# Semaphore bookkeeping of the far-destination path and of the first scatter of each layer (tensor and vector engines)

A Trainium2 kernel in raw Bass, reviewed for correctness before it was run.

## The reference

~~~python
import numpy as np
import jax
import jax.numpy as jnp
def _softmax(x, axis=-1):
    return jax.nn.softmax(x, axis=axis)
def _gelu(x):
    return jax.nn.gelu(x, approximate=True)
def _silu(x):
    return jax.nn.silu(x)
def _sigmoid(x):
    return jax.nn.sigmoid(x)
def _layernorm(x, axis=-1, eps=1e-05):
    m = jnp.mean(x, axis=axis, keepdims=True)
    v = jnp.var(x, axis=axis, keepdims=True)
    return (x - m) / jnp.sqrt(v + eps)
def _scatter_add(tgt, idx, src, axis=0):
    return tgt.at[idx].add(src)
def _segment_sum(src, seg, n):
    return jax.ops.segment_sum(src, seg, n)
kernel_name = 'mk_gnn_preln_d2_gnn_r8_002305'
def setup_inputs(seed: int=0):
    np.random.seed(seed)
    _w = jnp.asarray
    def _rec_inputs():
        import jax
        import jax.numpy as jnp
        _gk = jax.random.key(seed)
        x = -0.0005121 + 1.001 * jax.random.normal(jax.random.fold_in(_gk, 1), (12500, 32), jnp.float32)
        src = jax.random.randint(jax.random.fold_in(_gk, 2), (200000,), 0, 12500, jnp.int32)
        dst = jax.random.randint(jax.random.fold_in(_gk, 3), (200000,), 0, 12500, jnp.int32)
        _o = jnp.argsort(dst, stable=True)
        src = src[_o]
        dst = dst[_o]
        edge_attr_32 = 0.000216709 + 1.00012 * jax.random.normal(jax.random.fold_in(_gk, 12), (200000, 32), jnp.float32)
        edge_attr_4 = 0.000714719 + 1.00021 * jax.random.normal(jax.random.fold_in(_gk, 13), (200000, 4), jnp.float32)
        return (x, src, dst, edge_attr_32, edge_attr_4)
    x, src, dst, edge_attr_32, edge_attr_4 = _rec_inputs()
    def _L0_gnn_setup():
        import jax, jax.numpy as jnp
        import numpy as np
        MUL = 8
        N_NODES = 12500
        N_EDGES = 100000
        EDGE_DIM = 32
        MLP_DIM = 64
        W_NUMEL = 4 * MUL * MUL
        ALPHA = 0.25
        C110 = 1.0 / np.sqrt(3.0)
        SI_SCALE = 1.0 / np.sqrt(MUL)
        key = jax.random.key(seed)
        ks = jax.random.split(key, 10)
        node_attr = jax.random.normal(ks[0], (N_NODES, 4 * MUL), dtype=jnp.float32)
        edge_index = jax.random.randint(ks[1], (2, N_EDGES), 0, N_NODES, dtype=jnp.int64)
        edge_sh = jax.random.normal(ks[2], (N_EDGES, 4), dtype=jnp.float32)
        edge_feat = jax.random.normal(ks[3], (N_EDGES, EDGE_DIM), dtype=jnp.float32)
        W1 = jax.random.normal(ks[4], (EDGE_DIM, MLP_DIM), dtype=jnp.float32) / np.sqrt(EDGE_DIM)
        b1 = jnp.zeros((MLP_DIM,), dtype=jnp.float32)
        W2 = jax.random.normal(ks[5], (MLP_DIM, W_NUMEL), dtype=jnp.float32) / np.sqrt(MLP_DIM)
        b2 = jnp.zeros((W_NUMEL,), dtype=jnp.float32)
        si_w0 = jax.random.normal(ks[6], (MUL, MUL), dtype=jnp.float32)
        si_w1 = jax.random.normal(ks[7], (MUL, MUL), dtype=jnp.float32)
        return {'node_attr': node_attr, 'edge_index': edge_index, 'edge_sh': edge_sh, 'edge_feat': edge_feat, 'W1': W1, 'b1': b1, 'W2': W2, 'b2': b2, 'si_w0': si_w0, 'si_w1': si_w1}
    _L0_gnn_all = _L0_gnn_setup()
    _L0_gnn_in = {k: v for k, v in _L0_gnn_all.items() if k in ('W1', 'b1', 'W2', 'b2', 'si_w0', 'si_w1')}
    del _L0_gnn_all
    def _L1_gnn_setup():
        import jax, jax.numpy as jnp
        import numpy as np
        N_NODES = 12500
        N_EDGES = 200000
        D_FEAT = 32
        key = jax.random.key(seed)
        k_feat, k_src, k_dst = jax.random.split(key, 3)
        feat = jax.random.normal(k_feat, (N_NODES, D_FEAT), dtype=jnp.float32)
        eps = jnp.zeros((1,), dtype=jnp.float32)
        edge_src = jax.random.randint(k_src, (N_EDGES,), 0, N_NODES, dtype=jnp.int32)
        edge_dst = jax.random.randint(k_dst, (N_EDGES,), 0, N_NODES, dtype=jnp.int32)
        return {'feat': feat, 'eps': eps, 'edge_src': edge_src, 'edge_dst': edge_dst}
    _L1_gnn_all = _L1_gnn_setup()
    _L1_gnn_in = {k: v for k, v in _L1_gnn_all.items() if k in ('eps',)}
    del _L1_gnn_all
    return {'x': x, 'src': src, 'dst': dst, 'edge_attr_32': edge_attr_32, 'edge_attr_4': edge_attr_4, 'L0_gnn_W1': _L0_gnn_in['W1'], 'L0_gnn_b1': _L0_gnn_in['b1'], 'L0_gnn_W2': _L0_gnn_in['W2'], 'L0_gnn_b2': _L0_gnn_in['b2'], 'L0_gnn_si_w0': _L0_gnn_in['si_w0'], 'L0_gnn_si_w1': _L0_gnn_in['si_w1'], 'L1_gnn_eps': _L1_gnn_in['eps']}
def reference(x, src, dst, edge_attr_32, edge_attr_4, L0_gnn_W1, L0_gnn_b1, L0_gnn_W2, L0_gnn_b2, L0_gnn_si_w0, L0_gnn_si_w1, L1_gnn_eps):
    import jax
    import jax.numpy as jnp
    def _L0_gnn_ref(node_attr, edge_index, edge_sh, edge_feat, W1, b1, W2, b2, si_w0, si_w1):
        import jax, jax.numpy as jnp
        import numpy as np
        MUL = 8
        N_NODES = 12500
        N_EDGES = 100000
        EDGE_DIM = 32
        MLP_DIM = 64
        W_NUMEL = 4 * MUL * MUL
        ALPHA = 0.25
        C110 = 1.0 / np.sqrt(3.0)
        SI_SCALE = 1.0 / np.sqrt(MUL)
        n = node_attr.shape[0]
        e = edge_sh.shape[0]
        h = jax.nn.relu(edge_feat @ W1 + b1)
        w = (h @ W2 + b2).reshape(e, 4, MUL, MUL)
        w_000, w_011, w_101, w_110 = (w[:, 0], w[:, 1], w[:, 2], w[:, 3])
        s = node_attr[:, :MUL]
        v = node_attr[:, MUL:].reshape(n, MUL, 3)
        src, dst = (edge_index[0], edge_index[1])
        s_e = s[src]
        v_e = v[src]
        sh0 = edge_sh[:, 0]
        sh1 = edge_sh[:, 1:4]
        m0 = ALPHA * (jnp.einsum('ei,eio->eo', s_e * sh0[:, None], w_000) + C110 * jnp.einsum('eim,em,eio->eo', v_e, sh1, w_110))
        m1 = ALPHA * (jnp.einsum('ei,em,eio->eom', s_e, sh1, w_011) + jnp.einsum('eim,eio->eom', v_e * sh0[:, None, None], w_101))
        out0 = jax.ops.segment_sum(m0, dst, num_segments=n)
        out1 = jax.ops.segment_sum(m1.reshape(e, MUL * 3), dst, num_segments=n).reshape(n, MUL, 3)
        out0 = out0 + SI_SCALE * (s @ si_w0)
        out1 = out1 + SI_SCALE * jnp.einsum('nim,io->nom', v, si_w1)
        return jnp.concatenate([out0, out1.reshape(n, MUL * 3)], axis=-1)
    def _L1_gnn_ref(feat, eps, edge_src, edge_dst):
        import jax, jax.numpy as jnp
        import numpy as np
        N_NODES = 12500
        N_EDGES = 200000
        D_FEAT = 32
        neigh = jax.ops.segment_sum(feat[edge_src], edge_dst, num_segments=feat.shape[0])
        return (1.0 + eps) * feat + neigh
    edge_index = jnp.stack([src, dst])
    h = jnp.maximum(_layernorm(x, axis=-1), 0.0)
    x = x + _L0_gnn_ref(h, edge_index, edge_attr_4, edge_attr_32, L0_gnn_W1, L0_gnn_b1, L0_gnn_W2, L0_gnn_b2, L0_gnn_si_w0, L0_gnn_si_w1)
    h = jnp.maximum(_layernorm(x, axis=-1), 0.0)
    x = x + _L1_gnn_ref(h, L1_gnn_eps, src, dst)
    return x
_drawn_inputs = setup_inputs
def setup_inputs(seed=0):
    import zlib
    import numpy as np
    out = dict(_drawn_inputs(seed))
    spreads = {'L0_gnn_b1': (0.0, 0.1), 'L0_gnn_b2': (0.0, 0.1)}
    factors = {}
    for name, (base, spread) in spreads.items():
        noise = np.random.default_rng([zlib.crc32(name.encode()), seed]).standard_normal(out[name].shape)
        drawn = base * np.exp(spread * noise) if base else spread * noise
        out[name] = jnp.asarray(drawn.astype(out[name].dtype))
    for name, factor in factors.items():
        out[name] = (out[name] * factor).astype(out[name].dtype)
    return out
~~~

## The kernel before

This version passed the check below.

~~~python
from contextlib import ExitStack
import numpy as np
import concourse.bass as bass
from concourse import mybir
from concourse.alu_op_type import AluOpType as ALU
F32 = mybir.dt.float32
I32 = mybir.dt.int32
ACT = mybir.ActivationFunctionType
AX = mybir.AxisListType
P = 128
N_NODES, D = 12500, 32
N_EDGES, D_EDGE, D_MLP, MUL = 200000, 32, 64, 8
SLOTS = -(-N_NODES // P)
NODES = SLOTS * P
TILES = 8
GROUP = TILES * P
QUAD = TILES // 2 * P
GROUPS = 2 * -(-N_EDGES // (2 * GROUP))
EDGES = GROUPS * GROUP
PAIRS = GROUPS // 2
WIN = P
W_NUMEL = 4 * MUL * MUL
ALPHA = 0.25
C110 = 1.0 / float(np.sqrt(3.0))
SI_SCALE = 1.0 / float(np.sqrt(MUL))
EPS = 1e-5
CHUNK = 16
CHUNKS = -(-SLOTS // CHUNK)
def build(nc, x, src, dst_groups, dst_tiles, edge_t, sh, w1, b1, w2, b2, si0, si1, eps, out):
    table_1 = nc.dram_tensor("table_1", (NODES, D), F32).ap()
    table_2 = nc.dram_tensor("table_2", (NODES, D), F32).ap()
    group_table = nc.dram_tensor("group_table", (GROUPS * 2,), I32).ap()
    ctx = ExitStack()
    with ctx:
        def sb(name, shape, dt=F32):
            return ctx.enter_context(nc.sbuf_tensor(name, shape, dt))
        def ps(name, shape):
            return ctx.enter_context(nc.psum_tensor(name, shape, F32))
        def sem(name):
            return ctx.enter_context(nc.semaphore(name))
        x_nm = sb("x_nm", [P, SLOTS, D])
        h_nm = sb("h_nm", [P, SLOTS, D])
        scratch = sb("scratch", [P, SLOTS, D])
        stat = sb("stat", [P, 4, SLOTS])
        eps_ln = sb("eps_ln", [P, 1])
        eps_gin = sb("eps_gin", [P, 1])
        one_plus_eps = sb("one_plus_eps", [P, 1])
        iota_i = sb("iota_i", [P, P], I32)
        iota = sb("iota", [P, P])
        identity = sb("identity", [P, P])
        w1_sb = sb("w1_sb", [D_EDGE, D_MLP])
        b1_sb = sb("b1_sb", [D_MLP, 1])
        w2_sb = sb("w2_sb", [D_MLP + 1, W_NUMEL])
        si_sb = sb("si_sb", [P, P])
        h_t = sb("h_t", [P, 2, P])
        dst_g = sb("dst_g", [PAIRS, 2, GROUP], I32)
        lo_hi = sb("lo_hi", [PAIRS, 2, 2])
        base_flag = sb("base_flag", [PAIRS, 2, 2], I32)
        table = sb("table", [P, GROUPS, 2], I32)
        flags = sb("flags", [1, GROUPS])
        ones_row = sb("ones_row", [1, GROUPS])
        far_upto = sb("far_upto", [1, GROUPS])
        past = sb("past", [PAIRS, 2])
        far_rounds = sb("far_rounds", [1, GROUPS], I32)
        dst_i = sb("dst_i", [P, GROUPS * TILES], I32)
        dst_loc = sb("dst_loc", [P, GROUPS * TILES])
        idx = [sb(f"idx{j}", [P, TILES], I32) for j in range(2)]
        z = [sb(f"z{j}", [P, TILES, D]) for j in range(2)]
        sh_sb = [sb(f"sh{j}", [P, TILES, 4]) for j in range(2)]
        edge_sb = [sb(f"edge{j}", [D_EDGE, GROUP]) for j in range(2)]
        hid = [sb(f"hid{q}", [D_MLP + 1, QUAD]) for q in range(2)]
        onehot = [sb(f"onehot{j}", [P, TILES, WIN]) for j in range(2)]
        msg = [sb(f"msg{j}", [P, TILES, D]) for j in range(2)]
        u = sb("u", [P, TILES, 2 * MUL])
        v_sh = sb("v_sh", [P, TILES, MUL, 3])
        prod_a = [sb(f"prod_a{q}", [P, 4, MUL, 2 * MUL]) for q in range(2)]
        prod_bc = [sb(f"prod_bc{q}", [P, 4, 4, MUL, MUL]) for q in range(2)]
        sums = sb("sums", [P, TILES, 4, MUL])
        p_sh = sb("p_sh", [P, TILES, 3, MUL])
        far = sb("far", [P, TILES])
        onehot_far = sb("onehot_far", [P, TILES, WIN])
        rows_of = [slice(k * D, (k + 1) * D) for k in range(2)]
        acc_sb = sb("acc_sb", [2 * D, NODES + WIN])
        acc = [acc_sb[rows_of[k], :] for k in range(2)]
        hid_ps = [ps(f"hid_ps{q}", [P, QUAD]) for q in range(2)]
        w_ps = [ps(f"w_ps{q}", [P, 4, W_NUMEL]) for q in range(2)]
        win_ps = ps("win_ps", [P, 512])[:, 0:WIN]
        far_ps = ps("far_ps", [P, 512])[:, 0:WIN]
        s_x = sem("s_x")
        s_weights = sem("s_weights")
        s_dst = sem("s_dst")
        s_group_out = sem("s_group_out")
        s_group_in = sem("s_group_in")
        s_si = sem("s_si")
        s_iota = sem("s_iota")
        s_iota_f = sem("s_iota_f")
        s_ident = sem("s_ident")
        s_zero = sem("s_zero")
        s_ones = sem("s_ones")
        s_lo_hi = sem("s_lo_hi")
        s_past = sem("s_past")
        s_w2 = sem("s_w2")
        s_inv = sem("s_inv")
        s_flags = sem("s_flags")
        s_eps = sem("s_eps")
        s_base = sem("s_base")
        s_tables = sem("s_tables")
        s_ln = sem("s_ln")
        s_sq = sem("s_sq")
        s_std = sem("s_std")
        s_h = sem("s_h")
        s_table = [sem("s_table1"), sem("s_table2")]
        s_ht = sem("s_ht")
        s_ht_sb = sem("s_ht_sb")
        s_si_mm = sem("s_si_mm")
        s_x1 = sem("s_x1")
        s_nm = [sem("s_nm1"), sem("s_nm2")]
        s_nm_add = [sem("s_nm_add1"), sem("s_nm_add2")]
        s_x3 = sem("s_x3")
        s_out = sem("s_out")
        s_idx = [[sem(f"s_idx{k}{j}") for j in range(2)] for k in range(2)]
        s_z = [[sem(f"s_z{k}{j}") for j in range(2)] for k in range(2)]
        s_sh = [sem(f"s_sh{j}") for j in range(2)]
        s_edge = [sem(f"s_edge{j}") for j in range(2)]
        s_hid_mm = sem("s_hid_mm")
        s_hid = sem("s_hid")
        s_w_mm = sem("s_w_mm")
        s_onehot = [sem(f"s_onehot{k}") for k in range(2)]
        s_vsh = sem("s_vsh")
        s_u = sem("s_u")
        s_prod_bc = sem("s_prod_bc")
        s_prod = sem("s_prod")
        s_sum_bc = sem("s_sum_bc")
        s_sum_a = sem("s_sum_a")
        s_q = sem("s_q")
        s_msg = sem("s_msg")
        s_win = [sem(f"s_win{k}") for k in range(2)]
        s_acc = [sem(f"s_acc{k}") for k in range(2)]
        s_started = sem("s_started")
        s_far_done = sem("s_far_done")
        s_far_dst = [sem(f"s_far_dst{k}") for k in range(2)]
        s_far_onehot = [sem(f"s_far_onehot{k}") for k in range(2)]
        s_far_win = [sem(f"s_far_win{k}") for k in range(2)]
        s_far_acc = [sem(f"s_far_acc{k}") for k in range(2)]
        block = ctx.enter_context(nc.Block())
        @block.sync
        def _(sp):
            sp.dma_start(x_nm[:, :, :], x).then_inc(s_x, 16)
            sp.dma_start(eps_gin[:, :], eps.to_broadcast([P, 1])).then_inc(s_weights, 16)
            sp.dma_start(w1_sb[:, :], w1).then_inc(s_weights, 16)
            sp.dma_start(b1_sb[:, :], b1).then_inc(s_weights, 16)
            sp.dma_start(w2_sb[0:D_MLP, :], w2).then_inc(s_weights, 16)
            sp.dma_start(w2_sb[D_MLP:D_MLP + 1, :], b2).then_inc(s_weights, 16)
            sp.dma_start(dst_g[:, :, :], dst_groups).then_inc(s_dst, 16)
            sp.dma_start(dst_i[:, :], dst_tiles).then_inc(s_dst, 16)
            sp.wait_ge(s_zero, 1)
            for b in range(P // MUL):
                sp.dma_start(si_sb[b * MUL:(b + 1) * MUL, b * MUL:(b + 1) * MUL],
                             si0 if b % 4 == 0 else si1).then_inc(s_si, 16)
            def loads(g, i, j, first):
                if not first:
                    sp.wait_ge(s_z[0][j], 16 * TILES * i)
                sp.dma_start(idx[j][:, :], src[g, :, :]).then_inc(s_idx[0][j], 16)
                if not first:
                    sp.wait_ge(s_hid_mm, 2 * g - 2)
                sp.dma_start(edge_sb[j][:, :], edge_t[g, :, :]).then_inc(s_edge[j], 16)
                if not first:
                    sp.wait_ge(s_msg, g - 1)
                sp.dma_start(sh_sb[j][:, :, :], sh[g, :, :, :]).then_inc(s_sh[j], 16)
            for j in range(2):
                loads(j, 0, j, True)
            sp.wait_ge(s_h, 1)
            sp.dma_start(table_1.rearrange("(p s) d -> p s d", s=SLOTS), h_nm[:, :, :])\
              .then_inc(s_table[0], 16)
            sp.wait_ge(s_base, 2)
            sp.dma_start(group_table.rearrange("(p n) -> p n", n=4),
                         base_flag[:, :, :].rearrange("p a b -> p (a b)")).then_inc(s_group_out, 16)
            sp.wait_ge(s_group_out, 16)
            sp.dma_start(table[:, :, :].rearrange("p a b -> p (a b)"),
                         group_table.partition_broadcast(P)).then_inc(s_group_in, 16)
            with sp.Fori(1, PAIRS) as i:
                for j in range(2):
                    loads(2 * i + j, i, j, False)
            for j in range(2):
                sp.wait_ge(s_z[0][j], 16 * TILES * PAIRS)
                sp.dma_start(idx[j][:, :], src[j, :, :]).then_inc(s_idx[1][j], 16)
            sp.wait_ge(s_h, 2)
            sp.dma_start(table_2.rearrange("(p s) d -> p s d", s=SLOTS), h_nm[:, :, :])\
              .then_inc(s_table[1], 16)
            with sp.Fori(1, PAIRS) as i:
                for j in range(2):
                    sp.wait_ge(s_z[1][j], 16 * TILES * i)
                    sp.dma_start(idx[j][:, :], src[2 * i + j, :, :]).then_inc(s_idx[1][j], 16)
            for c in range(CHUNKS):
                a, b = c * CHUNK, min((c + 1) * CHUNK, SLOTS)
                sp.wait_ge(s_nm_add[1], c + 1)
                sp.dma_start(out[:, a:b, :], x_nm[:, a:b, :]).then_inc(s_out, 16)
            sp.wait_ge(s_out, 16 * CHUNKS)
        @block.gpsimd
        def _(pool):
            pool.iota(iota_i[:, :], pattern=[[1, P]], base=0, channel_multiplier=0).then_inc(s_iota, 1)
            pool.memset(identity[:, :], 0.0).then_inc(s_ident, 1)
            pool.memset(si_sb[:, :], 0.0).then_inc(s_zero, 1)
            pool.wait_ge(s_ident, 1)
            pool.affine_select(out=identity[:, :], in_=identity[:, :], compare_op=ALU.not_equal,
                               fill=1.0, base=0, pattern=[[-1, P]], channel_multiplier=1)\
                .then_inc(s_ident, 1)
            pool.memset(acc_sb[:, :], 0.0).then_inc(s_zero, 1)
            def gather(k, table_dram, i, j):
                pool.wait_ge(s_idx[k][j], 16 * (i + 1))
                pool.sem_inc(s_started, 1)
                for t in range(TILES):
                    pool.indirect_dma_start(
                        out=z[j][:, t, :], out_offset=None, in_=table_dram,
                        in_offset=bass.IndirectOffsetOnAxis(ap=idx[j][:, t:t + 1], axis=0),
                    ).then_inc(s_z[k][j], 16)
            pool.wait_ge(s_table[0], 16)
            for j in range(2):
                gather(0, table_1, 0, j)
            with pool.Fori(1, PAIRS) as i:
                for j in range(2):
                    pool.wait_ge(s_prod, 2 * (2 * i + j) - 2)
                    gather(0, table_1, i, j)
            pool.wait_ge(s_table[1], 16)
            for j in range(2):
                gather(1, table_2, 0, j)
            with pool.Fori(1, PAIRS) as i:
                for j in range(2):
                    pool.wait_ge(s_win[1], 2 * i + j - 1)
                    gather(1, table_2, i, j)
        @block.scalar
        def _(act):
            def norm(k):
                act.wait_ge(s_ln, 3 * k + 2)
                act.activation(scratch[:, :, :], h_nm[:, :, :], ACT.Square).then_inc(s_sq, 1)
                act.wait_ge(s_ln, 3 * k + 3)
                act.wait_ge(s_eps, 1)
                act.activation(stat[:, 2, :], stat[:, 1, :], ACT.Sqrt, bias=eps_ln[:, :],
                               scale=1.0 / D).then_inc(s_std, 1)
            norm(0)
            for n in range(-(-SLOTS // 4)):
                rows = min(4, SLOTS - 4 * n) * D
                act.wait_ge(s_ht, n + 1)
                if n >= 2:
                    act.wait_ge(s_si_mm, n - 1)
                act.activation(h_t[0:rows, n % 2, :], hid_ps[n % 2][0:rows, 0:P], ACT.Copy,
                               scale=SI_SCALE).then_inc(s_ht_sb, 1)
            act.wait_ge(s_weights, 80)
            act.wait_ge(s_ones, 2)
            def hidden(g, first):
                for q in range(2):
                    act.wait_ge(s_hid_mm, 2 * g + q + 1)
                    if not first:
                        act.wait_ge(s_w_mm, 2 * g + q - 1)
                    act.activation(hid[q][0:D_MLP, :], hid_ps[q][0:D_MLP, :], ACT.Relu,
                                   bias=b1_sb[:, :]).then_inc(s_hid, 1)
            hidden(0, True)
            hidden(1, False)
            with act.Fori(1, PAIRS) as i:
                for j in range(2):
                    hidden(2 * i + j, False)
            norm(1)
        @block.tensor
        def _(pe):
            def scatter(k, gg, j, rows):
                flag = pe.value_load(table[0:1, gg, 1:2], min_val=0, max_val=1)
                with pe.If(flag):
                    done = pe.value_load(far_rounds[0:1, bass.ds(gg, 1)], min_val=0, max_val=GROUPS * SLOTS)
                    with pe.Fori(0, SLOTS) as w:
                        pe.wait_ge(s_far_onehot[k], done + w + 1)
                        pe.wait_ge(s_far_acc[k], done + w)
                        for t in range(TILES):
                            mm = pe.matmul(far_ps[rows_of[k], :], rows[:, t, :], onehot_far[:, t, :],
                                           start=(t == 0), stop=(t == TILES - 1))
                        mm.then_inc(s_far_win[k], 1)
                pe.wait_ge(s_acc[k], gg)
                for t in range(TILES):
                    mm = pe.matmul(win_ps[rows_of[k], :], rows[:, t, :], onehot[j][:, t, :],
                                   start=(t == 0), stop=(t == TILES - 1))
                mm.then_inc(s_win[k], 1)
            def to_node_major(k):
                for c in range(CHUNKS):
                    if c >= 2:
                        pe.wait_ge(s_nm_add[k], c - 1)
                    nm = w_ps[c % 2][:, 0:2, :].rearrange("p a (s d) -> p (a s) d", d=D)
                    for s in range(c * CHUNK, min((c + 1) * CHUNK, SLOTS)):
                        mm = pe.matmul(nm[:, s % CHUNK, :], acc[k][:, s:NODES:SLOTS],
                                       identity[rows_of[k], rows_of[k]], start=True, stop=True)
                    mm.then_inc(s_nm[k], 1)
            pe.wait_ge(s_ident, 2)
            pe.wait_ge(s_h, 1)
            pe.wait_ge(s_si, 16 * (P // MUL))
            n_fours = -(-SLOTS // 4)
            def self_product(n):
                rows = min(4, SLOTS - 4 * n) * D
                c = n // 4
                nm = w_ps[c % 2][:, 0:2, :].rearrange("p a d -> p (a d)")
                pe.wait_ge(s_ht_sb, n + 1)
                if n % 4 == 0 and c >= 2:
                    pe.wait_ge(s_x1, c - 1)
                pe.matmul(nm[:, (n % 4) * P:(n % 4) * P + rows], h_t[0:rows, n % 2, :],
                          si_sb[0:rows, 0:rows], start=True, stop=True).then_inc(s_si_mm, 1)
            for n in range(n_fours):
                rows = min(4, SLOTS - 4 * n) * D
                if n >= 2:
                    pe.wait_ge(s_ht_sb, n - 1)
                pe.transpose(hid_ps[n % 2][0:rows, 0:P],
                             h_nm[:, 4 * n:4 * n + rows // D, :].rearrange("p s d -> p (s d)"),
                             identity[:, :]).then_inc(s_ht, 1)
                if n >= 1:
                    self_product(n - 1)
            self_product(n_fours - 1)
            pe.wait_ge(s_w2, 3)
            pe.wait_ge(s_weights, 80)
            def weights(g, i, j, first):
                pe.wait_ge(s_edge[j], 16 * (i + 1))
                for q in range(2):
                    if first:
                        pe.wait_ge(s_ht_sb, n_fours)
                    else:
                        pe.wait_ge(s_hid, 2 * g + q - 1)
                    pe.matmul(hid_ps[q][0:D_MLP, :], w1_sb[:, :],
                              edge_sb[j][:, q * QUAD:(q + 1) * QUAD],
                              start=True, stop=True).then_inc(s_hid_mm, 1)
                for q in range(2):
                    pe.wait_ge(s_hid, 2 * g + q + 1)
                    if first:
                        pe.wait_ge(s_x1, CHUNKS)
                    else:
                        pe.wait_ge(s_prod, 2 * g + q - 1)
                    for t in range(4):
                        mm = pe.matmul(w_ps[q][:, t, :], hid[q][:, t * P:(t + 1) * P], w2_sb[:, :],
                                       start=True, stop=True)
                    mm.then_inc(s_w_mm, 1)
            pe.wait_ge(s_tables, 2)
            weights(0, 0, 0, True)
            weights(1, 0, 1, False)
            pe.wait_ge(s_msg, 1)
            scatter(0, 0, 0, msg[0])
            with pe.Fori(1, PAIRS) as i:
                for j in range(2):
                    g = 2 * i + j
                    weights(g, i, j, False)
                    pe.wait_ge(s_msg, g)
                    scatter(0, g - 1, 1 - j, msg[1 - j])
            pe.wait_ge(s_msg, GROUPS)
            scatter(0, GROUPS - 1, 1, msg[1])
            pe.wait_ge(s_acc[0], GROUPS)
            to_node_major(0)
            def neighbours(g, i, j):
                pe.wait_ge(s_z[1][j], 16 * TILES * (i + 1))
                pe.wait_ge(s_onehot[1], g + 1)
                scatter(1, g, j, z[j])
            for j in range(2):
                neighbours(j, 0, j)
            with pe.Fori(1, PAIRS) as i:
                for j in range(2):
                    neighbours(2 * i + j, i, j)
            pe.wait_ge(s_acc[1], GROUPS)
            to_node_major(1)
        @block.vector
        def _(dve):
            def norm(k):
                dve.tensor_reduce(stat[:, 0, :], x_nm[:, :, :], AX.X, ALU.add).then_inc(s_ln, 1)
                dve.wait_ge(s_ln, 3 * k + 1)
                dve.scalar_tensor_tensor(
                    out=h_nm[:, :, :], in0=stat[:, 0, :].unsqueeze(2).broadcast_to([P, SLOTS, D]),
                    scalar=-1.0 / D, in1=x_nm[:, :, :], op0=ALU.mult, op1=ALU.add).then_inc(s_ln, 1)
                dve.wait_ge(s_sq, k + 1)
                dve.tensor_reduce(stat[:, 1, :], scratch[:, :, :], AX.X, ALU.add).then_inc(s_ln, 1)
                dve.wait_ge(s_std, k + 1)
                dve.reciprocal(stat[:, 3, :], stat[:, 2, :]).then_inc(s_inv, 1)
                dve.wait_ge(s_inv, k + 1)
                dve.scalar_tensor_tensor(
                    out=h_nm[:, :, :], in0=h_nm[:, :, :], scalar=0.0,
                    in1=stat[:, 3, :].unsqueeze(2).broadcast_to([P, SLOTS, D]),
                    op0=ALU.max, op1=ALU.mult).then_inc(s_h, 1)
            dve.memset(eps_ln[:, :], EPS).then_inc(s_eps, 1)
            dve.memset(ones_row[:, :], 1.0).then_inc(s_eps, 1)
            for q in range(2):
                dve.memset(hid[q][D_MLP:D_MLP + 1, :], 1.0).then_inc(s_ones, 1)
            dve.wait_ge(s_x, 16)
            norm(0)
            dve.wait_ge(s_dst, 32)
            dve.tensor_reduce(lo_hi[:, :, 0], dst_g[:, :, :], AX.X, ALU.min).then_inc(s_lo_hi, 1)
            dve.tensor_reduce(lo_hi[:, :, 1], dst_g[:, :, :], AX.X, ALU.max).then_inc(s_lo_hi, 1)
            dve.wait_ge(s_lo_hi, 2)
            dve.scalar_tensor_tensor(out=past[:, :], in0=lo_hi[:, :, 1], scalar=float(-WIN),
                                     in1=lo_hi[:, :, 0], op0=ALU.add, op1=ALU.subtract)\
               .then_inc(s_past, 1)
            dve.tensor_copy(base_flag[:, :, 0], lo_hi[:, :, 0]).then_inc(s_base, 1)
            dve.wait_ge(s_past, 1)
            dve.tensor_scalar(base_flag[:, :, 1], past[:, :], 0.0, None, ALU.is_ge).then_inc(s_base, 1)
            dve.wait_ge(s_weights, 80)
            part_a = w2_sb[:, 0:2 * MUL * MUL].rearrange("k (o i) -> k o i", i=2 * MUL)
            dve.tensor_scalar(part_a[:, :, MUL:], part_a[:, :, MUL:], ALPHA * C110, None, ALU.mult)\
               .then_inc(s_w2, 1)
            dve.tensor_scalar(part_a[:, :, 0:MUL], part_a[:, :, 0:MUL], ALPHA, None, ALU.mult)\
               .then_inc(s_w2, 1)
            dve.tensor_scalar(w2_sb[:, 2 * MUL * MUL:], w2_sb[:, 2 * MUL * MUL:], ALPHA, None, ALU.mult)\
               .then_inc(s_w2, 1)
            dve.tensor_scalar(one_plus_eps[:, :], eps_gin[:, :], 1.0, None, ALU.add).then_inc(s_eps, 1)
            dve.wait_ge(s_iota, 1)
            dve.tensor_copy(iota[:, :], iota_i[:, :]).then_inc(s_iota_f, 1)
            dve.wait_ge(s_group_in, 16)
            dve.tensor_tensor(dst_loc[:, :].rearrange("p (g t) -> p g t", t=TILES),
                              dst_i[:, :].rearrange("p (g t) -> p g t", t=TILES),
                              table[:, :, 0:1].broadcast_to([P, GROUPS, TILES]), ALU.subtract)\
               .then_inc(s_tables, 1)
            dve.tensor_scalar(flags[:, :], table[0:1, :, 1], float(SLOTS), None, ALU.mult)\
               .then_inc(s_flags, 1)
            dve.wait_ge(s_flags, 1)
            dve.wait_ge(s_eps, 2)
            dve.tensor_tensor_scan(far_upto[:, :], ones_row[:, :], flags[:, :], 0.0, ALU.mult, ALU.add)\
               .then_inc(s_flags, 1)
            dve.wait_ge(s_flags, 2)
            dve.tensor_tensor(far_rounds[:, :], far_upto[:, :], flags[:, :], ALU.subtract)\
               .then_inc(s_tables, 1)
            for c in range(CHUNKS):
                a, b = c * CHUNK, min((c + 1) * CHUNK, SLOTS)
                dve.wait_ge(s_si_mm, min(4 * (c + 1), -(-SLOTS // 4)))
                nm = w_ps[c % 2][:, 0:2, :].rearrange("p a (s d) -> p (a s) d", d=D)
                dve.tensor_tensor(x_nm[:, a:b, :], x_nm[:, a:b, :], nm[:, 0:b - a, :], ALU.add)\
                   .then_inc(s_x1, 1)
            dve.wait_ge(s_tables, 2)
            dve.wait_ge(s_iota_f, 1)
            dve.wait_ge(s_zero, 2)
            def one_hot(k, g, j):
                dve.tensor_tensor(
                    onehot[j][:, :, :], iota[:, :].unsqueeze(1).broadcast_to([P, TILES, WIN]),
                    dst_loc[:, bass.ds(g * TILES, TILES)].unsqueeze(2).broadcast_to([P, TILES, WIN]),
                    ALU.is_equal).then_inc(s_onehot[k], 1)
            def accumulate(k, gg, j, first):
                if not first:
                    dve.wait_ge(s_acc[k], gg)
                flag = dve.value_load(table[0:1, gg, 1:2], min_val=0, max_val=1)
                with dve.If(flag):
                    done = dve.value_load(far_rounds[0:1, bass.ds(gg, 1)], min_val=0, max_val=GROUPS * SLOTS)
                    at = bass.ds(gg * TILES, TILES)
                    dve.tensor_scalar(far[:, :], dst_loc[:, at], float(WIN), None, ALU.is_ge)\
                       .then_inc(s_far_dst[k], 1)
                    dve.drain()
                    dve.scalar_tensor_tensor(out=far[:, :], in0=dst_i[:, at], scalar=1.0,
                                             in1=far[:, :], op0=ALU.add, op1=ALU.mult)
                    dve.drain()
                    dve.tensor_scalar(far[:, :], far[:, :], -1.0, None, ALU.add)
                    with dve.Fori(0, SLOTS) as w:
                        dve.drain()
                        dve.wait_ge(s_far_win[k], done + w)
                        dve.tensor_tensor(
                            onehot_far[:, :, :], iota[:, :].unsqueeze(1).broadcast_to([P, TILES, WIN]),
                            far[:, :].unsqueeze(2).broadcast_to([P, TILES, WIN]),
                            ALU.is_equal).then_inc(s_far_onehot[k], 1)
                        dve.drain()
                        dve.tensor_scalar(far[:, :], far[:, :], float(-WIN), None, ALU.add)
                        dve.wait_ge(s_far_win[k], done + w + 1)
                        window = acc[k][:, bass.ds(w * WIN, WIN)]
                        dve.tensor_tensor(window, window, far_ps[rows_of[k], :], ALU.add)\
                           .then_inc(s_far_acc[k], 1)
                    dve.wait_ge(s_far_acc[k], done + SLOTS)
                    dve.sem_inc(s_far_done, 1)
                dve.wait_ge(s_win[k], gg + 1)
                base = dve.value_load(table[0:1, gg, 0:1], min_val=0, max_val=NODES - 1)
                window = acc[k][:, bass.ds(base, WIN)]
                dve.tensor_tensor(window, window, win_ps[rows_of[k], :], ALU.add).then_inc(s_acc[k], 1)
            def messages(g, i, j, first):
                m, zz, s = msg[j], z[j], sh_sb[j]
                if not isinstance(g, int):
                    dve.wait_ge(s_win[0], g - 1)
                one_hot(0, g, j)
                dve.wait_ge(s_z[0][j], 16 * TILES * (i + 1))
                dve.wait_ge(s_sh[j], 16 * (i + 1))
                if not first:
                    dve.wait_ge(s_u, 2 * g)
                    dve.wait_ge(s_prod, 2 * g)
                dve.tensor_tensor(
                    v_sh[:, :, :, :].rearrange("p t i m -> p t m i"),
                    zz[:, :, MUL:].rearrange("p t (m i) -> p t m i", m=3),
                    s[:, :, 1:4].unsqueeze(3).broadcast_to([P, TILES, 3, MUL]), ALU.mult)\
                   .then_inc(s_vsh, 1)
                dve.tensor_tensor(u[:, :, 0:MUL], zz[:, :, 0:MUL],
                                  s[:, :, 0:1].broadcast_to([P, TILES, MUL]), ALU.mult)\
                   .then_inc(s_u, 1)
                dve.wait_ge(s_vsh, g + 1)
                dve.tensor_reduce(u[:, :, MUL:], v_sh[:, :, :, :], AX.X, ALU.add).then_inc(s_u, 1)
                for q in range(2):
                    ts = slice(4 * q, 4 * q + 4)
                    w = w_ps[q]
                    dve.wait_ge(s_w_mm, 2 * g + q + 1)
                    if not first:
                        dve.wait_ge(s_sum_bc, 2 * g + q - 1)
                    dve.tensor_tensor(
                        prod_bc[q][:, :, 0, :, :],
                        w[:, :, 128:192].rearrange("p t (o i) -> p t o i", i=MUL),
                        zz[:, ts, 0:MUL].unsqueeze(2).broadcast_to([P, 4, MUL, MUL]), ALU.mult)\
                       .then_inc(s_prod_bc, 1)
                    for c in range(3):
                        dve.tensor_tensor(
                            prod_bc[q][:, :, 1 + c, :, :],
                            w[:, :, 192:256].rearrange("p t (o i) -> p t o i", i=MUL),
                            zz[:, ts, MUL * (1 + c):MUL * (2 + c)].unsqueeze(2)
                            .broadcast_to([P, 4, MUL, MUL]), ALU.mult).then_inc(s_prod_bc, 1)
                    dve.wait_ge(s_u, 2 * g + 2)
                    if not first:
                        dve.wait_ge(s_sum_a, 2 * g + q - 1)
                    dve.tensor_tensor(
                        prod_a[q][:, :, :, :],
                        w[:, :, 0:128].rearrange("p t (o i) -> p t o i", i=2 * MUL),
                        u[:, ts, :].unsqueeze(2).broadcast_to([P, 4, MUL, 2 * MUL]), ALU.mult)\
                       .then_inc(s_prod, 1)
                if not first:
                    dve.wait_ge(s_q, 2 * g)
                for q in range(2):
                    ts = slice(4 * q, 4 * q + 4)
                    dve.wait_ge(s_prod_bc, 8 * g + 4 * q + 4)
                    dve.tensor_reduce(sums[:, ts, :, :].rearrange("p t c o -> p (t c o)"),
                                      prod_bc[q][:, :, :, :, :].rearrange("p t c o i -> p (t c o) i"),
                                      AX.X, ALU.add).then_inc(s_sum_bc, 1)
                    dve.wait_ge(s_prod, 2 * g + q + 1)
                    dve.tensor_reduce(m[:, ts, 0:MUL], prod_a[q][:, :, :, :], AX.X, ALU.add)\
                       .then_inc(s_sum_a, 1)
                dve.wait_ge(s_sum_bc, 2 * g + 2)
                dve.tensor_tensor(
                    m[:, :, MUL:].rearrange("p t (m o) -> p t m o", m=3), sums[:, :, 1:4, :],
                    s[:, :, 0:1].unsqueeze(3).broadcast_to([P, TILES, 3, MUL]), ALU.mult)\
                   .then_inc(s_q, 1)
                if not first:
                    dve.wait_ge(s_msg, g)
                dve.tensor_tensor(
                    p_sh[:, :, :, :], sums[:, :, 0:1, :].broadcast_to([P, TILES, 3, MUL]),
                    s[:, :, 1:4].unsqueeze(3).broadcast_to([P, TILES, 3, MUL]), ALU.mult)\
                   .then_inc(s_q, 1)
                dve.wait_ge(s_q, 2 * g + 2)
                dve.wait_ge(s_sum_a, 2 * g + 2)
                dve.tensor_tensor(
                    m[:, :, MUL:], m[:, :, MUL:], p_sh[:, :, :, :].rearrange("p t m o -> p t (m o)"),
                    ALU.add).then_inc(s_msg, 1)
            messages(0, 0, 0, True)
            messages(1, 0, 1, False)
            accumulate(0, 0, 0, True)
            with dve.Fori(1, PAIRS) as i:
                for j in range(2):
                    g = 2 * i + j
                    messages(g, i, j, False)
                    accumulate(0, g - 1, 1 - j, False)
            accumulate(0, GROUPS - 1, 1, False)
            def add_chunks(k):
                for c in range(CHUNKS):
                    a, b = c * CHUNK, min((c + 1) * CHUNK, SLOTS)
                    dve.wait_ge(s_nm[k], c + 1)
                    nm = w_ps[c % 2][:, 0:2, :].rearrange("p a (s d) -> p (a s) d", d=D)
                    dve.tensor_tensor(x_nm[:, a:b, :], x_nm[:, a:b, :], nm[:, 0:b - a, :], ALU.add)\
                       .then_inc(s_nm_add[k], 1)
            add_chunks(0)
            dve.wait_ge(s_nm_add[0], CHUNKS)
            norm(1)
            dve.wait_ge(s_h, 2)
            dve.wait_ge(s_eps, 3)
            dve.scalar_tensor_tensor(out=x_nm[:, :, :], in0=h_nm[:, :, :], scalar=one_plus_eps[:, :],
                                     in1=x_nm[:, :, :], op0=ALU.mult, op1=ALU.add).then_inc(s_x3, 1)
            one_hot(1, 0, 0)
            one_hot(1, 1, 1)
            accumulate(1, 0, 0, True)
            with dve.Fori(1, PAIRS) as i:
                for j in range(2):
                    g = 2 * i + j
                    dve.wait_ge(s_win[1], g - 1)
                    one_hot(1, g, j)
                    accumulate(1, g - 1, 1 - j, False)
            accumulate(1, GROUPS - 1, 1, False)
            dve.wait_ge(s_x3, 1)
            add_chunks(1)
FEATURES = np.concatenate([np.arange(MUL), MUL + np.arange(3 * MUL).reshape(MUL, 3).T.ravel()])
def weight_order():
    cols = np.arange(W_NUMEL).reshape(4, MUL, MUL)
    w_000, w_011, w_101, w_110 = (c.T for c in cols)
    return np.concatenate([np.concatenate([w_000, w_110], axis=1).ravel(), w_011.ravel(), w_101.ravel()])
def kernel(x, src, dst, edge_attr_32, edge_attr_4, L0_gnn_W1, L0_gnn_b1, L0_gnn_W2, L0_gnn_b2,
           L0_gnn_si_w0, L0_gnn_si_w1, L1_gnn_eps):
    import concourse.bacc as bacc
    from concourse.bass_utils import run_bass_kernel_spmd
    def padded(a, n, value=0):
        a = np.asarray(a)
        out = np.full((n,) + a.shape[1:], value, a.dtype)
        out[:a.shape[0]] = a
        return out
    order = weight_order()
    dst_p = padded(dst, EDGES, NODES - 1)
    arrays = {
        "x": padded(x, NODES)[:, FEATURES].reshape(P, SLOTS, D),
        "src": padded(src, EDGES).reshape(GROUPS, P, TILES),
        "dst_groups": dst_p.reshape(PAIRS, 2, GROUP),
        "dst_tiles": dst_p.reshape(GROUPS, P, TILES).transpose(1, 0, 2).reshape(P, GROUPS * TILES),
        "edge_t": padded(edge_attr_32, EDGES).reshape(GROUPS, P, TILES, D_EDGE)
        .transpose(0, 3, 2, 1).reshape(GROUPS, D_EDGE, GROUP),
        "sh": padded(edge_attr_4, EDGES).reshape(GROUPS, P, TILES, 4),
        "w1": np.asarray(L0_gnn_W1),
        "b1": np.asarray(L0_gnn_b1).reshape(D_MLP, 1),
        "w2": np.asarray(L0_gnn_W2)[:, order],
        "b2": np.asarray(L0_gnn_b2)[order].reshape(1, W_NUMEL),
        "si0": np.asarray(L0_gnn_si_w0),
        "si1": np.asarray(L0_gnn_si_w1),
        "eps": np.asarray(L1_gnn_eps).reshape(1, 1),
    }
    nc = bacc.Bacc("TRN2", target_bir_lowering=False, num_devices=1)
    args, ins = [], {}
    for name, a in arrays.items():
        a = np.ascontiguousarray(a)
        ins[f"in_{name}"] = a
        args.append(nc.dram_tensor(f"in_{name}", a.shape, mybir.dt.from_np(a.dtype),
                                   kind="ExternalInput").ap())
    args.append(nc.dram_tensor("out_nodes", (P, SLOTS, D), F32, kind="ExternalOutput").ap())
    build(nc, *args)
    r = run_bass_kernel_spmd(nc, [ins], core_ids=[0])
    got = r.results[0]["out_nodes"].reshape(NODES, D)[:N_NODES]
    back = np.empty(D, np.int64)
    back[FEATURES] = np.arange(D)
    return np.ascontiguousarray(got[:, back])
~~~

## The change

The far path hands one PSUM buffer, `far_ps`, and one mask, `onehot_far`, back and forth between the tensor and vector engines. The change gives `s_far_acc` and `s_far_win` one initial credit each from the vector engine and raises every wait on them by one, so no round waits for the value zero. The scatter of group 0 also drops its wait for zero accumulations, since nothing has used the window before it. Data flow and arithmetic are meant to stay the same.

~~~diff
--- before.py
+++ after.py
@@ -267,14 +267,15 @@
                 with pe.If(flag):
                     done = pe.value_load(far_rounds[0:1, bass.ds(gg, 1)], min_val=0, max_val=GROUPS * SLOTS)
                     with pe.Fori(0, SLOTS) as w:
                         pe.wait_ge(s_far_onehot[k], done + w + 1)
-                        pe.wait_ge(s_far_acc[k], done + w)
+                        pe.wait_ge(s_far_acc[k], done + w + 1)
                         for t in range(TILES):
                             mm = pe.matmul(far_ps[rows_of[k], :], rows[:, t, :], onehot_far[:, t, :],
                                            start=(t == 0), stop=(t == TILES - 1))
                         mm.then_inc(s_far_win[k], 1)
-                pe.wait_ge(s_acc[k], gg)
+                if not (isinstance(gg, int) and gg == 0):
+                    pe.wait_ge(s_acc[k], gg)
                 for t in range(TILES):
                     mm = pe.matmul(win_ps[rows_of[k], :], rows[:, t, :], onehot[j][:, t, :],
                                    start=(t == 0), stop=(t == TILES - 1))
                 mm.then_inc(s_win[k], 1)
@@ -374,8 +375,11 @@
                 dve.scalar_tensor_tensor(
                     out=h_nm[:, :, :], in0=h_nm[:, :, :], scalar=0.0,
                     in1=stat[:, 3, :].unsqueeze(2).broadcast_to([P, SLOTS, D]),
                     op0=ALU.max, op1=ALU.mult).then_inc(s_h, 1)
+            for k in range(2):
+                dve.sem_inc(s_far_acc[k], 1)
+                dve.sem_inc(s_far_win[k], 1)
             dve.memset(eps_ln[:, :], EPS).then_inc(s_eps, 1)
             dve.memset(ones_row[:, :], 1.0).then_inc(s_eps, 1)
             for q in range(2):
                 dve.memset(hid[q][D_MLP:D_MLP + 1, :], 1.0).then_inc(s_ones, 1)
@@ -445,20 +449,20 @@
                     dve.drain()
                     dve.tensor_scalar(far[:, :], far[:, :], -1.0, None, ALU.add)
                     with dve.Fori(0, SLOTS) as w:
                         dve.drain()
-                        dve.wait_ge(s_far_win[k], done + w)
+                        dve.wait_ge(s_far_win[k], done + w + 1)
                         dve.tensor_tensor(
                             onehot_far[:, :, :], iota[:, :].unsqueeze(1).broadcast_to([P, TILES, WIN]),
                             far[:, :].unsqueeze(2).broadcast_to([P, TILES, WIN]),
                             ALU.is_equal).then_inc(s_far_onehot[k], 1)
                         dve.drain()
                         dve.tensor_scalar(far[:, :], far[:, :], float(-WIN), None, ALU.add)
-                        dve.wait_ge(s_far_win[k], done + w + 1)
+                        dve.wait_ge(s_far_win[k], done + w + 2)
                         window = acc[k][:, bass.ds(w * WIN, WIN)]
                         dve.tensor_tensor(window, window, far_ps[rows_of[k], :], ALU.add)\
                            .then_inc(s_far_acc[k], 1)
-                    dve.wait_ge(s_far_acc[k], done + SLOTS)
+                    dve.wait_ge(s_far_acc[k], done + SLOTS + 1)
                     dve.sem_inc(s_far_done, 1)
                 dve.wait_ge(s_win[k], gg + 1)
                 base = dve.value_load(table[0:1, gg, 0:1], min_val=0, max_val=NODES - 1)
                 window = acc[k][:, bass.ds(base, WIN)]
~~~

## The check

The check is the build for the chip, then a run in the instruction-level simulator with its race detector on. The run must end, and the outputs must be finite and agree with the reference within bounds. The ways it can end:

A. it passes
B. a data race: two accesses to the same memory (SBUF, PSUM or DRAM) that nothing orders, a PSUM bank conflict among them
C. a semaphore race: a wait that different increments can meet, or an increment or clear that is not ordered with a wait and can change what the wait sees
D. deadlock or hang: instructions wait on each other for ever, whether the build finds the cycle, the simulator stops, or the run times out
E. NaN or inf turns up in an output or on the way
F. wrong values: finite, but they differ from the reference by more than the check allows
G. a read of memory that was never written or still holds another tile's data, or an access out of bounds
H. the build refuses the kernel: no space, an operand or instruction that the hardware rules do not allow, or a check of the builder such as low-precision accumulation
I. the chip stops the program with an error

## The review, before the run

**Credits against waits in the far path.** `s_far_acc[k]` and `s_far_win[k]` now start at 1 through `dve.sem_inc`. Take a flagged group with `done` = 98·m earlier rounds, at round w.
- The vector engine waits `s_far_win >= done + w + 1`. The value is 1 + done + w once all earlier rounds' matmuls have finished. It then writes `onehot_far`, which brings `s_far_onehot` to done + w + 1.
- The tensor engine waits for that value and for `s_far_acc >= done + w + 1`, which is the credit plus done + w additions. Its last matmul brings `s_far_win` to done + w + 2.
- The vector engine waits `done + w + 2`, adds `far_ps` into `acc`, and brings `s_far_acc` to done + w + 2.
- After w = 97 the total is done + 99, and the closing wait is `done + SLOTS + 1` = done + 99.

All five waits are shifted consistently and none was left behind. `s_far_onehot` received no credit and its wait is unchanged. At most 196·98 rounds give values near 19,300, barely above the old maximum.

**Two incrementing engines on `s_far_win`.** This is the place that deserves the least trust: the vector engine adds the credit and the tensor engine adds the rest. The first tensor-engine increment needs `s_far_onehot >= 1`. That increment comes from a vector instruction placed after the credit and after the wait for 1. The credit therefore precedes every matmul increment, and the wait for 1 cannot be met by a matmul. The wait for 2 needs both. `s_far_acc` is incremented by the vector engine alone.

**`sem_inc` as a sequencer operation.** The Trainium skill, "PSUM — Partial Sum Buffer", warns that an increment on a sequencer-only instruction does not signal completion of earlier engine work. Here the credit stands for an empty buffer and no data, and it is issued before any vector instruction. Real completions still ride on `mm.then_inc` and on the final `tensor_tensor`.

**Does the far path run?** The destinations are sorted, and 1024 edges at 16 per node span about 64 nodes, with a deviation of a few nodes. The flag needs a span of at least 128. Padding (704 edges with node 12543) sits only in group 195, whose lowest node is near 12480, a span near 63. All flags should be 0, so both `If` bodies are skipped. Only the four `sem_inc` calls and the dropped wait execute.

**The dropped wait.** `if not (isinstance(gg, int) and gg == 0)` removes only `wait_ge(s_acc[k], 0)`, which ordered nothing.
- In layer 0 the first scatter still waits `s_msg >= 1`, which covers `msg[0]` and the earlier `onehot[0]`. `win_ps` has had no user.
- In layer 1, `neighbours(0, 0, 0)` waits on `s_z[1][0]` and `s_onehot[1]`. It writes partitions 32–63 of `win_ps`, and layer 0's reads ended behind `pe.wait_ge(s_acc[0], GROUPS)`.
- `gg` = 1 in the layer 1 prologue is an int but not 0, so its wait stays. Loop expressions such as `g - 1` are not ints, so they wait too.
- On the vector side, `accumulate(k, 0, 0, True)` still waits `s_win[k] >= 1`.

**Build.** `dve.sem_inc` was already used on `s_far_done`. The wait expressions keep the same form with other constants, so register use should not grow. No tile, bank or shape changes.

**End state.** Four semaphores finish at 1 with no executed wait on them. `s_started` is already left incremented and never waited on, so a leftover count is accepted.

**Numerics and memory.** No operand, access pattern or order of additions changes. Gathers, messages, norms and output chunks are as in the version that passed.

Remaining doubt: a detector that rejects any semaphore incremented from two engines, even in a branch not taken.

A 92%, B 1%, C 3%, D 1.5%, E 0.3%, F 0.7%, G 0.3%, H 1%, I 0.2%.

Forecast: A

## The result

The version passed the check.

## Which parts matter

Each of these was run through the same check:

- the change without its part at lines 271 to 271 (from `pe.wait_ge(s_far_acc[k], done + w)`) of the kernel before: passed the check
- the change without its part at lines 276 to 276 (from `pe.wait_ge(s_acc[k], gg)`) of the kernel before: passed the check
- the change without its part at lines 378 to 378 (from `dve.memset(eps_ln[:, :], EPS).then_inc(s_eps, 1)`) of the kernel before: passed the check

## Why

**What the runs show about the far path.** The third run decides most. Without the part at line 378 the four `dve.sem_inc` credits are gone, while the raised waits remain.

In code order, the vector engine would first wait at `dve.wait_ge(s_far_win[k], done + w + 1)`. With `done` = 0 and w = 0 that asks for 1. Only `mm.then_inc(s_far_win[k], 1)` could supply it. The tensor engine reaches those matmuls only after `pe.wait_ge(s_far_onehot[k], done + w + 1)`, and that count is raised by the vector instruction behind the blocked wait. One flagged group would therefore hang.

That run passed, so no group in the check's inputs was flagged and neither far-path `If` body ran. This fits sorted destinations: 1024 edges over about 64 nodes, against the 128 that `float(-WIN)` and `ALU.is_ge` require. The padding group spans about 63.

**What the check exercised.** Of the change, only two things executed: four increments on semaphores that no executed wait reads, and the first scatter of each layer without its wait.

The dropped wait was `pe.wait_ge(s_acc[k], gg)` with `gg` = 0. A counter that starts at 0 already meets it, so it ordered nothing. The second run, with the wait kept, passed as well. What does order the first scatter:
- Layer 0 waits `pe.wait_ge(s_msg, 1)`, and `win_ps` has no earlier user.
- Layer 1 waits on `s_z[1][0]` and `s_onehot[1]`. The readers of layer 0's window finished before `pe.wait_ge(s_acc[0], GROUPS)`, and layer 1 writes other partitions through `rows_of[1]`.
- `accumulate` reads the window only after `dve.wait_ge(s_win[k], gg + 1)`.

The guard is narrow: `isinstance(gg, int) and gg == 0`. A slip to `isinstance(gg, int)` alone would also have dropped the wait for `gg` = 1 in layer 1's prologue. The matmuls could then overwrite `win_ps` before the first addition had read it. That is not run.

**The far path by reading.** With the credit, round w goes as follows:
1. The vector engine passes at 1 + done + w on `s_far_win` and brings `s_far_onehot` to done + w + 1.
2. The tensor engine passes, with `s_far_acc` at 1 + done + w, and brings `s_far_win` to done + w + 2.
3. The vector engine adds `far_ps` and brings `s_far_acc` to done + w + 2.
4. After w = 97, `dve.wait_ge(s_far_acc[k], done + SLOTS + 1)` asks for done + 99, which is the value reached.

The likely slip is one unraised wait. If `done + w + 2` had stayed `done + w + 1`, the addition could read `far_ps` before that round's matmuls ended. If the tensor engine's wait had stayed `done + w`, the credit would make it one round loose. The loop's leading `dve.drain()` still puts the previous addition before the next one-hot, so the data order would survive. The first run left exactly this part out and passed, but with the far path idle it cannot tell.

**Not settled.** No run shown executes a far round. The new counts there rest on reading alone, as does what the race detector would say of `s_far_win`, which two engines would increment.

## On a chip

By the code and the third run, the far path is idle on these inputs, so a chip run on the same data would leave the raised waits untested too. The Trainium skill's page "PSUM — Partial Sum Buffer" says that a sequencer-only increment is no completion signal; here the credits stand for no earlier work, so that warning does not bite. Whether the counts left at 1 are cleared before a second run of the kernel rests on nothing shown.

## The review in hindsight

The forecast was right. The deciding step was the paragraph asking "Does the far path run?", which worked out a span of about 64 nodes against the 128 needed and a padding group near 63. It concluded that "Only the four `sem_inc` calls and the dropped wait execute", and the run without the credits supports exactly that.

The credit table was also traced to its end, including the closing wait at done + 99, and the dropped wait was correctly read as a wait for zero.

Two numbers are loose. The diff raises four waits, not the five of "All five waits are shifted consistently"; the fifth wait in the list, on `s_far_onehot`, is unchanged, as the review itself says next. And 196·98 is 19,208, so with the credit the top count is 19,209, not "near 19,300". Nothing depends on either.

## What to carry to other kernels

When a change shifts a semaphore's start value, list every wait on it and check that each moved by the same amount, the closing wait after the loop included. Ask as well whether the test inputs take the branch: here removing the credits, which would hang one flagged group, still passed, so, apart from the build, the pass vouches only for the code outside that branch. A wait for zero on a counter that starts at zero orders nothing, but the guard that removes it must match only that case.
